# A change to a kernel

A Trainium2 kernel in raw Bass. Each change is traced through the code before it is run; then its result is given, and at the end why.

## The inputs

The reference program's inputs, by name, type and shape:

~~~text
x: float32 [6250, 128]
src: int32 [206250]
dst: int32 [206250]
edge_attr_64: float32 [206250, 64]
edge_weight: float32 [206250]
L0_gnn_Wk: float32 [128, 128]
L0_gnn_bk: float32 [128]
L0_gnn_Wm: float32 [128, 128]
L0_gnn_bm: float32 [128]
L0_gnn_Wq: float32 [128, 128]
L0_gnn_bq: float32 [128]
L0_gnn_W1: float32 [128, 128]
L0_gnn_b1: float32 [128]
L0_gnn_gamma: float32 [128]
L0_gnn_beta: float32 [128]
L0_gnn_W2: float32 [128, 128]
L0_gnn_b2: float32 [128]
L1_gnn_Wq: float32 [128, 128]
L1_gnn_bq: float32 [128]
L1_gnn_Wk: float32 [128, 128]
L1_gnn_bk: float32 [128]
L1_gnn_Wv: float32 [128, 128]
L1_gnn_bv: float32 [128]
L1_gnn_We: float32 [64, 8]
L1_gnn_be: float32 [8]
L1_gnn_Wo: float32 [128, 128]
L1_gnn_bo: float32 [128]
L2_gnn_W: float32 [4, 128, 32]
L2_gnn_a_src: float32 [4, 32, 1]
L2_gnn_a_dst: float32 [4, 32, 1]
L3_gnn_W1: float32 [128, 128]
L3_gnn_b1: float32 [128]
L3_gnn_W2: float32 [128, 128]
L3_gnn_b2: float32 [128]
~~~

## The kernel

This version passes the check below. Parts that the changes do not touch are left out, as marked.

~~~python
from contextlib import ExitStack
import concourse.bass as bass
from concourse import mybir
F32 = mybir.dt.float32
I32 = mybir.dt.int32
I16 = mybir.dt.int16
BF16 = mybir.dt.bfloat16
ALU = mybir.AluOpType
ACT = mybir.ActivationFunctionType
AX = mybir.AxisListType
P = 128
N, D, E = 6250, 128, 206250
# ... lines 13 to 18 left out
T = 1612
EP = P * T
K = 13
IT = T // K
assert EP >= E and T % (2 * K) == 0
PADN = 6271
assert N <= PADN < NPAD
NN = PADN // P + 1
# ... lines 27 to 38 left out
class Seq:
# ... lines 40 to 44 left out
    def value(self, k):
        return self.base + k if self.i is None else self.i * self.per + (self.base + k)
    def wait(self):
        self.eng.wait_ge(self.sem, self.value(self.k))
    def do(self, ins):
        self.did(ins)
        self.wait()
# ... lines 52 to 60 left out
def graph_layers_kernel(nc, A, out):
    with ExitStack() as ctx:
        def sb(name, shape, dt=F32):
            return ctx.enter_context(nc.sbuf_tensor(name, shape, dt))
        sems = {}
        def S(name):
            if name not in sems:
                sems[name] = ctx.enter_context(nc.semaphore(name))
            return sems[name]
# ... lines 70 to 73 left out
        def line(v):
            return Line(v, S("line_steps"), line_total)
        def dram(name, shape, dt=F32):
            return nc.dram_tensor(name, shape, dt).ap()
        psB = ctx.enter_context(nc.psum_tensor("psB", [P, 4, 512], F32))
        psR = ctx.enter_context(nc.psum_tensor("psR", [P, 4, 512], F32))
        psC = psR[:, 0:2, :].rearrange("p a b -> p (a b)")
        psA = psR[:, 2, :]
# ... lines 82 to 86 left out
        ident = sb("ident", [P, P])
        ones = sb("ones", [P, P])
        before = sb("before", [P, P])
        after = sb("after", [P, P])
# ... lines 91 to 100 left out
        bncol = sb("bncol", [P, 8])
        we_wide = sb("we_wide", [P, WE_AT + P])
        be_col = sb("be_col", [P, 1])
        wo_1 = sb("wo_1", [P, D])
        bo_1 = sb("bo_1", [P, D])
        w_2 = sb("w_2", [P, D + 8])
        avec = sb("avec", [P, 2, D])
        w3raw = sb("w3raw", [P, 2, D])
        w3t = sb("w3t", [P, 2, D])
        b3 = sb("b3", [P, 2, D])
        oth_i = [sb(f"oth_i{o}", [P, T + 2 * K], I32) for o in range(2)]
        restart = [sb(f"restart{o}", [P, IT, K + 1], BF16) for o in range(2)]
        ew = sb("ew", [P, T])
        endix = [sb(f"endix{o}", [P, NB], I32) for o in range(2)]
        spos = [sb(f"spos{o}", [P, NB], I32) for o in range(2)]
# ... lines 116 to 121 stand in the diff
        region = sb("region", [P, 2 * K * (WS + D)])
        rows_s = [region[:, b * K * WS:(b + 1) * K * WS].rearrange("p (t w) -> p t w", w=WS) for b in range(2)]
        rows_d = [region[:, 2 * K * WS + b * K * D:2 * K * WS + (b + 1) * K * D].rearrange("p (t w) -> p t w", w=D) for b in range(2)]
        ix_s = [sb(f"ix_s{b}", [P, K], I32) for b in range(2)]
        pay = [sb(f"pay{b}", [P, K, PW]) for b in range(2)]
        s_max = sb("s_max", [P, 8, K + 1])
        m_ext = sb("m_ext", [P, 8, K + 1])
        rst = sb("rst", [P, 8, K + 1])
        dd = sb("dd", [P, 8, K + 1])
        ww = sb("ww", [P, 8, K])
        WORK = 14900
        work = sb("work", [P, WORK])
        at = [0]
        def nb(g):
            return min(BPG, NN - g * BPG)
# ... lines 137 to 147 left out
        psrow = [w_view(K * 144) for _ in range(2)]
# ... lines 149 to 162 left out
        pcol_i = [sb(f"pcol_i{b}", [P, KE], I32) for b in range(2)]
# ... lines 164 to 166 left out
        eid_i = region[:, 2 * C:3 * C].bitcast(I32)
        HT = T // 2
        raw_src = region[:, 0:T].bitcast(I32)
        raw_dst = region[:, 2 * C:2 * C + T].bitcast(I32)
        same = region[:, 0:T]
        cmp_n = region[:, C:2 * C]
        seg_i = region[:, 3 * C:3 * C + T].bitcast(I32)
# ... lines 174 to 179 left out
        nid_i = sb("nid_i", [P, NB], I32)
        part_i = sb("part_i", [P, 8], I32)
        diag2 = sb("diag2", [P, 2, P])
        end_rows = [sb(f"end_rows{o}", [P, 2 * P]) for o in range(2)]
        ends_i = sb("ends_i", [P, 2], I32)
# ... lines 185 to 188 left out
        NB2 = IT // 2
# ... lines 190 to 192 left out
        nt_i = [sb(f"nt_i{o}", [P, NB2 + 1], I32) for o in range(2)]
# ... lines 194 to 211 left out
        next_i = sb("next_i", [P, 1], I32)
        flag_f = sb("flag_f", [P, 2])
        flag_i = sb("flag_i", [P, 1], I32)
# ... lines 215 to 221 left out
        src_rows = [work[:, 0:HT].bitcast(I16), work[:, HT:2 * HT].bitcast(I16), region[:, 2 * C + HT:2 * C + 2 * HT].bitcast(I16),
                    region[:, 3 * C + 2 * T:3 * C + 2 * T + HT].bitcast(I16), tab_flat[:, 0:HT].bitcast(I16)]
        pays = [pay0, hst2[:, :, :].rearrange("p j d -> p (j d)")[:, 0:KP * PW].rearrange("p (t w) -> p t w", w=PW)]
        payT = hst[:, :, :].rearrange("p j d -> p (j d)")[:, 0:PT * P].rearrange("p (k r) -> p k r", r=P)
        psrow_src = [stat[:, :, :, :].rearrange("p j a h -> p (j a h)")[:, b * K * 12:(b + 1) * K * 12] for b in range(2)]
        keys_dram = dram("keys_in", [2, P, C])
        sorted_dram = dram("keys_sorted", [2, P * C])
        pay_dram = dram("payload", [EP, PW])
        paya_dram = dram("payload_by_dst", [EP, PW])
        q0_t = dram("q0", [NN * P, D])
        k0_t = dram("k0", [NN * P, D])
        qm0_t = dram("qm0", [NN * P, 264])
        q1_t = dram("q1", [NN * P, D])
        kv1_t = dram("kv1", [NN * P, 2 * D])
# ... lines 236 to 241 stand in the diff
        edx_t = dram("start_ed2", [EP + NPAD, 4])
        class Pass:
            def __init__(self, name, H, dh, soft, tabs, tabd, near, W):
                self.name, self.H, self.dh, self.soft = name, H, dh, soft
                self.tabs, self.tabd, self.near, self.W = tabs, tabd, near, W
                self.o = 0 if name == "pB" else 1
                self.HF = near.shape[1] if near is not None else D
                self.made = 3 if near is not None else 2
                self.F = H * (dh + 1) if soft else D
                self.ps = dram(f"state_{name}", [EP + 1, W])
            def s(self, what):
# ... lines 253 to 258 stand in the diff
                hold = self.near is not None
                return {"free0": 1 + half, "free1": 1 + half, "prep": 3, "dotted": IT * hold, "steps": self.steps * IT,
                        "near_in0": 16 * half * hold, "near_in1": 16 * half * hold, "made": self.made * IT, "held": IT * hold,
                        "laid": 1 + IT, "carried": 1 + IT, "laid0": half, "laid1": half, "arg": exps, "decay": exps, "scanned": IT,
                        "sent0": 16 + 16 * half, "sent1": 16 + 16 * half, "ends_in0": 16 * nb_like(NG + 1 & ~1), "ends_in1": 16 * nb_like(NG | 1), "ends_ready": NG,
                        "carry_dve": 3 if self.soft else 1, "carry_pe": 3 if self.soft else 1, "carry_act": 4 * self.soft,
                        "head_in": 16 * hold, "prow_in": 16, "patched": 1,
                        "prow_out": 16}[what]
            def base(self, what):
                return sum(q.total(what) for q in passes[:passes.index(self)])
            def on(self, what, value):
                return self.s(what), value + self.base(what)
        PB = Pass("pB", H0, 0, True, k0_t, q0_t, qxb_t, 12)
        PA = Pass("pA", H0, 32, False, qm0_t, k0_t, qxa_t, D)
        P1 = Pass("p1", H1, 16, True, kv1_t, q1_t, qxa_t, 144)
        P2 = Pass("p2", H2, 32, True, h2_t, ed2_t, edx_t, 136)
# ... lines 275 to 280 stand in the diff
            q.maxima_ps = near_ps[:, 0:1024] if q.early else psC
            q.turned_ps = near_ps[:, 1024:2048] if q.early else near_ps[:, 0:1024]
        few = PB.F * (K + 1)
        PB.zt, PB.prod = spare(0, D * (K + 1)), spare(1792, K * D).rearrange("p (t f) -> p t f", f=D)
        PB.bv, PB.abig, PB.st = [spare(8448 + i * few, few) for i in range(3)]
        PB.psrow = psrow_src
        PB.steps, PB.needs = 9, [("spread_out", 16 * NN)]
        PA.steps, PA.needs = 6, [("edges_ready", 1), ("qm_out", 16 * NG), ("spread_out", 32 * NN)]
        P1.steps, P1.needs = 8, [("j1_out0", 32 * (NG + 1 >> 1)), ("j1_out1", 32 * (NG >> 1))]
        P2.steps, P2.needs = 11, [("j2_out0", 32 * (NG + 1 >> 1)), ("j2_out1", 32 * (NG >> 1))]
        P3.steps, P3.needs = 3, [("j3_out", 16 * NG)]
        PB.started = [("spread_out", 16 * NN)]
        PA.started = [("spread_out", 32 * NN)]
        SCATTER = [16 * nb_like(NG + 1 & ~1), 16 * nb_like(NG | 1)]
        P1.started = [(f"scat_out{b}", SCATTER[b]) for b in range(2)]
# ... lines 296 to 301 left out
        def constants_pool(g):
            g.memset(ident[:, :], 0.0).then_inc(S("c_fill"), 1)
# ... lines 304 to 313 left out
            g.affine_select(out=ident[:, :], in_=ident[:, :], compare_op=ALU.not_equal, fill=1.0, base=0,
# ... lines 315 to 334 left out
        def zeros_chunk_sp(sp, i):
            c = 2 * K // 2
            sp.dma_start(qxa_t[0:EP, :].rearrange("(p r) w -> p (r w)", p=P)[:, bass.ds(i * (2 * K * D), 2 * K * D)].rearrange("p (r w) -> p r w", w=2 * D),
                         zero_t[:, 0:2 * D].unsqueeze(1).to_broadcast([P, c, 2 * D])).then_inc(S("zeroed_a"), 16)
        def padding_dve(v):
            nc.vector.memset(X.bitcast(I32), PADN).then_inc(S("padded"), 1)
            nc.vector.memset(Y.bitcast(I32), PADN).then_inc(S("padded"), 1)
            nc.vector.memset(xsb[:, N // P:NB, :], 0.0).then_inc(S("padded"), 1)
            nc.vector.memset(next_i[:, :], PADN).then_inc(S("padded"), 1)
            nc.vector.memset(eps_t[:, :], EPS).then_inc(S("padded"), 1)
            nc.vector.memset(ctz[:, :], 0.0).then_inc(S("dummies"), 1)
            for o in range(2):
                nc.vector.memset(oth_i[o][:, T:T + 2 * K], 0).then_inc(S("dummies"), 1)
# ... lines 348 to 353 left out
            nc.vector.memset(seg_i[PAD_ROW:P, PAD_COL:T], PADN).then_inc(S("dummies"), 1)
            nc.vector.memset(oth_i[1][PAD_ROW:P, PAD_COL:T], PADN).then_inc(S("dummies"), 1)
# ... lines 356 to 365 left out
            q = line(v)
# ... lines 367 to 375 left out
        def loads_sp(sp):
# ... lines 377 to 387 left out
            for name, dst in (("src", X), ("dst", Y)):
                d = dst.bitcast(I32)
# ... lines 390 to 419 left out
            for q in passes:
                sp.dma_start(q.ps[EP:EP + 1, :], ctz[:, 0:q.W]).then_inc(S("dummy_rows"), 16)
            edges_in(sp, (("dst", seg_i), ("src", oth_i[1])), S("edges_in"))
        NLOADS = 6 + 6 + 3 + 3 + 3 + 2 + 1 + 6
        NDUMMY = 5
        def keys_dve(v):
            v.wait_ge(S("ends_in"), 96)
            v.wait_ge(S("consts"), CONSTS)
            q = line(v)
            srcs, dsts = X.bitcast(I32), Y.bitcast(I32)
            kb, ka = keyin[0].bitcast(I32), keyin[1].bitcast(I32)
# ... lines 431 to 450 left out
        def flag_dve(v):
            q = line(v)
# ... lines 453 to 456 left out
        def unsorted(eng):
            eng.wait_ge(S("keys_made"), 3)
            return eng.value_load(flag_i[0:1, 0:1], min_val=0, max_val=1)
# ... lines 460 to 497 left out
        def sort_dve(v, o):
# ... lines 499 to 511 left out
            def flip_signed(to, a, uppers, j):
                (t0, t1), ((lo0, _), (lo1, _)) = pairs_by_sign(to, j), pairs_by_sign(a, j)
                (_, hi0), (_, hi1) = pairs_by_sign(uppers, j)
# ... lines 515 to 571 left out
        def sort_act(act, o, lp):
            for back in range(2):
                turn = 2 * (lp - 1) + back
                for h in range(2):
# ... lines 576 to 580 left out
                    nc.scalar.copy(to, a).then_inc(S("sort_uppers"), 1)
        def sort_pe(pe, o, lp):
            n = sum(range(1, LOGC + 1)) + sum(range(1, lp)) + LOGC * (lp - 1)
            for back in range(2):
# ... lines 585 to 588 left out
                for h in range(2):
                    pe.wait_ge(S("sort_steps"), o * SORT_STEPS + steps[h])
                    for c in range(C // P):
                        if (c // 4 % 2 if back and lp > 1 else c // 8) == h:
                            ins = nc.tensor.transpose(sum_ps[:, c * P:(c + 1) * P], keys[:, c * P:(c + 1) * P], ident[:, :])
# ... lines 594 to 606 left out
        def proj_on(nm, what, value):
            before = "j1 j2 j3".split().index(nm)
            return S("proj_" + what), value + before * (NG + (what in ("tr", "ht")))
        def norm_dve(v, nm, g, q=None):
# ... lines 611 to 620 left out
        def factors_dve(v, nm, g):
            q = line(v)
# ... lines 623 to 639 left out
        def take_dve(v, nm, ncol, g):
            n, b = nb(g), g % 2
            v.wait_ge(*proj_on(nm, "mm", g + 1))
            if g > 1:
                v.wait_ge(S(f"{nm}_out{b}"), 32 * (g // 2))
                v.wait_ge(S(f"scat_out{b}"), SCATTERED.index(nm) * SCATTER[b] + 16 * nb_like(g))
# ... lines 646 to 651 left out
        def proj_turn_pe(pe, nm, g):
            pe.wait_ge(*proj_on(nm, "norm", g + 1))
            pe.wait_ge(*proj_on(nm, "ht", g + 1))
            for j in range(nb(g)):
                ins = nc.tensor.transpose(psA[:, j * P:(j + 1) * P], hst[:, j, :], ident[:, :])
# ... lines 657 to 664 left out
        def proj_act(act, nm, g):
# ... lines 666 to 668 left out
            nc.scalar.copy(hT[:, 1, 0:nb(g) * P], psA[:, 0:nb(g) * P]).then_inc(S("proj_ht"), 1)
        def proj_sp(sp, nm, tabs):
            for g in range(NG):
                sp.wait_ge(*proj_on(nm, "norm" if nm == "j3" else "tab", g + 1))
                for t, a, z in tabs:
                    src = blocks(h3_all, g) if nm == "j3" else tabs2[g % 2][:, 0:nb(g), a:z]
                    sp.dma_start(rows_of(t, g), src).then_inc(S("j3_out" if nm == "j3" else f"{nm}_out{g % 2}"), 16)
        def beside_sort_dve(v):
            flag_dve(v)
            q = line(v)
# ... lines 679 to 705 left out
        def proj0_sort_act(act):
# ... lines 707 to 710 left out
            for g in range(NG):
# ... lines 712 to 714 left out
                nc.scalar.copy(hT[:, 0, :], psB[:, 3, :]).then_inc(S("ht0"), 1)
# ... lines 716 to 726 left out
                nc.scalar.copy(near_qk[:, :, g * BPG:g * BPG + n, :], psB[:, 0:2, 0:n * D].rearrange("p k (j d) -> p k j d", d=D))
                nc.scalar.copy(tab_m[g % 2][:, 0:n, :], psB[:, 2, 0:n * D].rearrange("p (j d) -> p j d", d=D)).then_inc(S("tab0"), 1)
            for lp in range(len(BEFORE_GROUP) + 1, LOGP + 1):
                sort_act(act, 0, lp)
        def proj0_sort_pe(pe):
            pe.wait_ge(S("act_made"), 2 * NB + 5)
            for g in range(NG):
# ... lines 734 to 736 left out
                for j in range(BPG):
                    ins = nc.tensor.transpose(psB[:, 3, j * P:(j + 1) * P], hst[:, j, :], ident[:, :])
# ... lines 739 to 764 left out
        def scatter_pool(g_, nm, a, z, t):
            for g in range(NG):
                g_.wait_ge(*proj_on(nm, "tab", g + 1))
                for j in range(nb(g)):
                    k = g * BPG + j
                    g_.indirect_dma_start(t, bass.IndirectOffsetOnAxis(ap=spos[1][:, k:k + 1], axis=0), tabs2[g % 2][:, j, a:z], None)\
# ... lines 771 to 780 left out
        def dst_act(act, again):
# ... lines 782 to 786 left out
            def do(ins):
                did(ins)
                act.wait_ge(S("dst_steps"), steps[0])
# ... lines 790 to 794 left out
            did(nc.scalar.copy(seg16[1].bitcast(I16), seg_i))
            did(nc.scalar.copy(segf[1], seg_i))
            do(nc.scalar.copy(head_i[1][:, :], seg_i[:, 0:1]))
# ... lines 798 to 800 left out
            did(nc.scalar.mul(diag2[:, 0, :], ident[:, :], segf[1][:, 0:1]))
            do(nc.scalar.mul(diag2[:, 1, :], ident[:, :], segf[1][:, T - 1:T]))
            act.wait_ge(S("dst_rows"), again + 1)
            do(nc.scalar.copy(end_rows[1][:, :], psB[:, 0, 0:2 * P]))
# ... lines 805 to 810 left out
            did(nc.scalar.copy(nt_i[1][:, 0:NN], nt_q[1][:, 0:NN]))
# ... lines 812 to 817 left out
        def dst_pool(g_, again):
# ... lines 819 to 821 left out
            for j in range(NN):
                if j >= 4:
                    g_.wait_ge(S("nt_counted"), again * NN + j - 3)
                g_.indirect_dma_start(dst_rows[j % 4], None, keyrow_t[1], bass.IndirectOffsetOnAxis(ap=nt_i[1][:, j:j + 1], axis=0))\
# ... lines 826 to 833 left out
        def again_sp(sp):
            sp.wait_ge(S("nt_counted"), NN)
            sp.dma_start(raw_dst, sorted_dram[1, 0:EP].bitcast(I32).rearrange("(p t) -> p t", t=T)).then_inc(S("raw_in"), 16)
            sp.wait_ge(S("raw_in"), 16)
        def again_dve(v):
# ... lines 839 to 843 left out
            q.do(nc.vector.tensor_scalar(oth_i[1][:, 0:T], raw_dst, 0x3FFFF, 0, ALU.bitwise_and, ALU.bitwise_or))
# ... lines 845 to 855 left out
        def src_sp(sp):
            sp.dma_start(raw_src, sorted_dram[0, 0:EP].bitcast(I32).rearrange("(p t) -> p t", t=T)).then_inc(S("raw_in"), 16)
            sp.wait_ge(S("tables_made"), 2)
            sp.dma_start(keyrow_t[0], seg16[0].bitcast(I16)).then_inc(S("keyrow_out"), 16)
        def src_pe(pe):
            pe.wait_ge(S("tables_made"), 1)
            nc.tensor.matmul(psC[:, 0:2 * P], ones[:, :], diag2[:, :, :].rearrange("p a b -> p (a b)"), start=True, stop=True).then_inc(S("ends_rows"), 1)
            for g in range(NG):
# ... lines 864 to 867 left out
                if g == DST_AT:
                    pe.wait_ge(S("nt_cum"), g + 2)
                    nc.tensor.matmul(psA[:, 0:NN], down1[:, :], nt_c[1][:, 1:NN + 1], start=True, stop=False)
                    nc.tensor.matmul(psA[:, 0:NN], wrap1[:, :], nt_c[1][:, 0:NN], start=False, stop=True).then_inc(S("nt_prev"), 1)
# ... lines 872 to 878 left out
        def src_pool(g_):
# ... lines 880 to 882 left out
            for g in range(NG + ROWS_LEAD):
                if g < NG:
                    for j in range(g * BPG, g * BPG + nb(g)):
# ... lines 886 to 890 left out
                        g_.indirect_dma_start(src_rows[j % 5], None, keyrow_t[0], bass.IndirectOffsetOnAxis(ap=nt_i[0][:, j:j + 1], axis=0))\
# ... lines 892 to 894 left out
                if g >= ROWS_LEAD:
                    k = g - ROWS_LEAD
                    g_.wait_ge(S("nodes_ready"), k + 1)
                    for j in range(k * BPG, k * BPG + nb(k)):
                        g_.indirect_dma_start(qxb_t, bass.IndirectOffsetOnAxis(ap=spos[0][:, j:j + 1], axis=0), near_qk[:, 0, j, :], None).then_inc(S("spread_out"), 16)
        def spread_dst_pool(g_):
            g_.wait_ge(S("zeroed_a"), 16 * (IT // 2))
            for j in range(NN):
                g_.indirect_dma_start(qxa_t, bass.IndirectOffsetOnAxis(ap=spos[1][:, j:j + 1], axis=0), near_qk[:, 1, j, :], None).then_inc(S("spread_out"), 16)
# ... lines 904 to 919 left out
        def src_dve(v):
            q = line(v)
# ... lines 922 to 931 left out
            for h in range(2):
                q.did(nc.vector.tensor_scalar(diag2[:, h, :], ident[:, :], ends_f[:, h:h + 1], None, ALU.mult))
# ... lines 934 to 950 left out
            def rest_of_keys():
                q.did(nc.vector.tensor_copy(head_i[0][:, :], seg_i[:, 0:1]))
                q.did(nc.vector.tensor_scalar(oth_i[0][:, 0:T], raw_src, 0x1FFF, 0, ALU.bitwise_and, ALU.bitwise_or))
# ... lines 954 to 956 left out
            def dst_begins():
                v.wait_ge(S("nt_prev"), DST_AT + 2)
                begins_dve(v, q, 1, 0, NN, psA[:, 0:NN])
# ... lines 960 to 971 left out
        def masks_dve(v, q, o):
            seg, first, last = segf[o], end_rows[o][:, 0:P], end_rows[o][:, P:2 * P]
# ... lines 974 to 978 left out
            q.did(nc.vector.scalar_tensor_tensor(out=contT[o][:, :], in0=first, scalar=seg[:, T - 1:T], in1=after[:, :],
                                                 op0=ALU.is_equal, op1=ALU.mult))
            q.do(nc.vector.scalar_tensor_tensor(out=bias2[o][:, :], in0=last, scalar=seg[:, 0:1], in1=before[:, :],
# ... lines 982 to 985 left out
        def payload_in(sp, c):
# ... lines 987 to 996 left out
            for j, (a, z, k) in enumerate(parts):
# ... lines 998 to 1001 left out
                sp.dma_start(attrs[b][a:z, 0:k, :], A["edge_attr_64"][bass.ds(r, n), :].rearrange("(p t) w -> p t w", t=k)).then_inc(done, 16)
                sp.dma_start(pcol_i[b][a:z, 0:k], A["src"][bass.ds(r, n)].rearrange("(p t) -> p t", t=k)).then_inc(done, 16)
                sp.dma_start(pcol_f[b][a:z, 0:k], A["edge_weight"][bass.ds(r, n)].rearrange("(p t) -> p t", t=k)).then_inc(done, 16)
        def payload_out(sp, c):
            sp.wait_ge(S("pay_made"), c + 1)
            for t in (pay_dram, paya_dram):
                sp.dma_start(t[bass.ds(c * (P * KE), P * KE), :].rearrange("(p t) w -> p (t w)", t=KE), pays[c % 2][:, 0:KE, :].rearrange("p t w -> p (t w)")).then_inc(S(f"pay_out{c % 2}"), 16)
        PAY_AT = KE // 2 * P
        pay_ps = sum_ps[:, PAY_AT:PAY_AT + PT * P].rearrange("p (k r) -> p k r", r=P)
        def payload_pe(pe):
            def back(c):
                pe.wait_ge(S("pay_copied"), 2 * c + 2)
                for k in range(PT):
                    ins = nc.tensor.transpose(pay_ps[:, k, :], payT[:, k, :], ident[:, :])
                ins.then_inc(S("pay_mm"), 1)
            pe.wait_ge(*PB.on("prep", 3))
            for c in range(NPAY):
# ... lines 1019 to 1021 left out
                for u in range(KE // 2):
                    ins = nc.tensor.transpose(sum_ps[:, u * P:(u + 1) * P],
                                              attrs[c % 2][:, 2 * u:2 * u + 2, :].rearrange("p a w -> p (a w)"), ident[:, :])
# ... lines 1025 to 1037 left out
        def payload_act(act, c):
            if c < NPAY:
                act.wait_ge(S("attr_tr"), c + 1)
            if c:
                act.wait_ge(S("pay_mm"), 2 * c)
                nc.scalar.copy(pays[(c - 1) % 2][:, :, 2:10].rearrange("p (k t) w -> p k t w", k=PT),
# ... lines 1044 to 1048 left out
            nc.scalar.copy(attrT[:, :, :].rearrange("p a b -> p (a b)"), sum_ps[:, 0:PAY_AT])\
# ... lines 1050 to 1052 left out
            nc.scalar.copy(pays[b][:, 0:KE, 0:1].rearrange("p t w -> p (t w)"), pcol_i[b][:, :]).then_inc(S("pay_cols"), 1)
            nc.scalar.copy(pays[b][:, 0:KE, 1:2].rearrange("p t w -> p (t w)"), pcol_f[b][:, :]).then_inc(S("pay_cols"), 1)
            act.wait_ge(S("pay_cols"), c * 2 + 2)
            act.sem_inc(S("attr_free"), 1)
        def paysort_pool(g_):
            for b in range(2):
                g_.wait_ge(S(f"pay_out{b}"), 16 * NPAY)
            with g_.Fori(0, IT // 2) as i:
                for b in range(2):
# ... lines 1062 to 1064 left out
                    g_.tensor_copy(ix_s[b][:, :], oth_i[1][:, bass.ds(i * (2 * K) + b * K, K)]).then_inc(S(f"paya_ix{b}"), 1)
                    g_.wait_ge(S(f"paya_ix{b}"), i + 1)
                    g_.sem_inc(S("pool_go"), 1)
                    for k in range(K):
                        g_.indirect_dma_start(pay[b][:, k, :], None, pay_dram, bass.IndirectOffsetOnAxis(ap=ix_s[b][:, k:k + 1], axis=0))\
                          .then_inc(S(f"paya_in{b}"), 16)
        def paysort_dve(v):
            for b in range(2):
                v.sem_inc(S(f"paya_cols{b}"), 1)
            with v.Fori(0, IT // 2) as i:
                for b in range(2):
                    v.wait_ge(S(f"paya_in{b}"), i * (16 * K) + 16 * K)
                    cols = bass.ds(i * (2 * K) + b * K, K)
                    nc.vector.tensor_copy(oth_i[1][:, cols], pay[b][:, :, 0]).then_inc(S(f"paya_cols{b}"), 1)
                    nc.vector.tensor_copy(ew[:, cols], pay[b][:, :, 1]).then_inc(S(f"paya_cols{b}"), 1)
            for b in range(2):
                v.wait_ge(S(f"paya_cols{b}"), IT + 1)
        def weights_sp(sp):
            sp.wait_ge(S("ew_padded"), 1)
            edges_in(sp, (("edge_weight", ew),), S("ew_in"))
        def paysort_sp(sp):
            for b in range(2):
                sp.sem_inc(S(f"paya_out{b}"), 16)
            with sp.Fori(0, IT // 2) as i:
                for b in range(2):
                    sp.wait_ge(S(f"paya_in{b}"), i * (16 * K) + 16 * K)
                    sp.dma_start(paya_dram.rearrange("(p t) w -> p t w", t=T)[:, bass.ds(i * (2 * K) + b * K, K), :],
                                 pay[b][:, :, :]).then_inc(S(f"paya_out{b}"), 16)
            for b in range(2):
                sp.wait_ge(S(f"paya_out{b}"), 16 * (IT // 2) + 16)
        def pass_pool(g_, q):
            wd_s = q.tabs.shape[1]
            for nm in q.needs:
# ... lines 1098 to 1112 stand in the diff
            return a[:, 0:f * (K + 1)].rearrange("p (f t) -> p f t", t=K + 1)
        def head_rows(q, at=0):
            base = near_ps[:, D * (K + 1):] if q is PB else sum_ps[:, HEADS_AT:]
            return base[:, at:at + q.H * (K + 1)].rearrange("p (h t) -> p h t", t=K + 1)
        def weights_at(q, b):
            if q is P3:
                return near_ps[:, b * 512:b * 512 + K]
            return sum_ps[:, HEADS_AT:HEADS_AT + q.H * K].rearrange("p (h t) -> p h t", t=K)
        def decay_at(q, b):
            return q.abig if q is PB or q is P3 and b else q.bv
        def terms(q):
            return f_by_t(q.bv if q is PB else sum_ps, q.F)
        def pass_dve(v, q):
            H, dh, F, HF = q.H, q.dh, q.F, q.HF
            f2 = lambda a: a.rearrange("p h t -> p (h t)")
# ... lines 1128 to 1139 left out
            for b in range(2):
                nc.vector.tensor_copy(ix_s[b][:, :], oth_i[q.o][:, b * K:(b + 1) * K]).then_inc(q.s(f"free{b}"), 1)
# ... lines 1142 to 1144 left out
                nc.vector.tensor_tensor_scan(near_ps[:, 0:m], near_ps[:, 0:m], q.zt[:, 0:m], 0.0, ALU.mult, ALU.add).then_inc(q.s("held"), 1)
            def half(i, b, last):
                c = Seq(v, q.s("steps"), q.base("steps") + b * q.steps, i, 2 * q.steps)
                t0 = i * (2 * K) + b * K
                cols = bass.ds(t0, K)
                rs, rd = rows_s[b], rows_d[b]
                n = i * 2 + b
                s = head_rows(q)[:, :, 1:K + 1]
                def carried():
                    v.wait_ge(*q.on("carried", n + 1))
                def leave():
                    if q is P1:
                        c.wait()
                        v.sem_inc(q.s(f"free{b}"), 1)
                        return
# ... lines 1160 to 1166 stand in the diff
                    nc.vector.tensor_tensor(q.prod, rs[:, :, 0:D], hv[:, :, 1:K + 1].rearrange("p f t -> p t f"), ALU.mult).then_inc(q.s("dotted"), 1)
                    v.wait_ge(*q.on("dotted", n + 1))
                    if q is not PB:
                        carried()
                    c.did(nc.vector.tensor_reduce(s.rearrange("p h t -> p t h"), q.prod.rearrange("p t (h d) -> p t h d", h=H), AX.X, ALU.add))
                if q is PB:
                    leave()
                if q is PA:
                    c.wait()
                    c.did(nc.vector.tensor_tensor(heads(ww, q), s, rs[:, :, 2 * D:2 * D + H].rearrange("p t h -> p h t"), ALU.subtract))
                if q is P1:
                    v.wait_ge(S(f"bias_in{b}"), i * 16 + 16)
                    c.wait()
                    c.do(nc.vector.scalar_tensor_tensor(out=s, in0=s, scalar=float(dh) ** -0.5, in1=pay[b][:, :, 2:2 + H].rearrange("p t h -> p h t"),
# ... lines 1181 to 1188 left out
                if q.soft:
# ... lines 1190 to 1195 left out
                    if q is P1:
                        v.wait_ge(q.own("restarts"), n + 2)
                    else:
                        c.did(nc.vector.tensor_copy(rsh[:, :, 1:K + 1], restart[q.o][:, bass.ds(n, 1), 1:K + 1].to_broadcast([P, H, K])))
# ... lines 1200 to 1206 left out
                if q.soft or q is PA:
                    c.wait()
                    v.sem_inc(q.s("arg"), 1)
                    if not last:
                        hold_rows(n + 1)
                    elif q.early:
                        maxima_dve(v, q, line(v))
# ... lines 1214 to 1217 left out
                if q is P3:
# ... lines 1219 to 1239 left out
            for i in range(IT // 2 - 1):
                for b in range(2):
                    half(i, b, False)
            for b in range(2):
                half(IT // 2 - 1, b, b == 1)
        def near_rows_act(act, q, i, b):
# ... lines 1246 to 1249 left out
            nc.scalar.copy(f_by_t(q.zt, q.HF)[:, :, 1:K + 1].rearrange("p f t -> p t f"), rows_d[b][:, :, :].rearrange("p t w -> p (t w)")[:, 0:K * q.HF].rearrange("p (t f) -> p t f", f=q.HF))\
              .then_inc(q.s("made"), 1)
        def near_start_act(act, q, i, b):
            n = i * 2 + b
            if isinstance(i, int) and i == 0 and b == 0:
                act.wait_ge(*q.on("head_in", 16))
                nc.scalar.copy(f_by_t(q.zt, q.HF)[:, :, 0:1], head[:, 0:q.HF].unsqueeze(2)).then_inc(q.s("made"), 1)
            else:
                act.wait_ge(*q.on("dotted", n))
                nc.scalar.copy(f_by_t(q.zt, q.HF)[:, :, 0:1], f_by_t(near_ps, q.HF)[:, :, K:K + 1]).then_inc(q.s("made"), 1)
            act.wait_ge(*q.on("made", n * 3 + 2))
            nc.scalar.activation(f_by_t(near_ps, q.HF), restart[q.o][:, bass.ds(n, 1), :].to_broadcast([P, q.HF, K + 1]), ACT.Exp).then_inc(q.s("made"), 1)
        def plain_decay_act(act, q, i, b):
            n = i * 2 + b
            return nc.scalar.activation(f_by_t(decay_at(q, b), q.F), restart[q.o][:, bass.ds(n, 1), :].to_broadcast([P, q.F, K + 1]), ACT.Exp)
        def restarts_act(act, q, n):
            nc.scalar.copy(heads(rst, q)[:, :, 1:K + 1], restart[q.o][:, bass.ds(n, 1), 1:K + 1].to_broadcast([P, q.H, K])).then_inc(q.own("restarts"), 1)
        def next_rows_act(act, q, i, b):
            nc.scalar.copy(ix_s[b][:, :], oth_i[q.o][:, bass.ds(i * (2 * K) + b * K + 2 * K, K)]).then_inc(q.own(f"next{b}"), 1)
        def weighted_act(act, q, i, b):
            nc.scalar.copy(weights_at(q, b), cnt[:, bass.ds(i * (2 * K) + b * K, K)]).then_inc(q.s("made"), 1)
            plain_decay_act(act, q, i, b).then_inc(q.s("made"), 1)
        def pass_act(act, q):
# ... lines 1273 to 1278 left out
            def two(i, last):
                for b in range(2):
                    n = i * 2 + b
                    final = last and b
                    if q.near is not None and q is not PB and not final:
                        near_start_act(act, q, i + b, 1 - b)
                    if q is P1 and not last:
# ... lines 1286 to 1303 left out
                    if q.near is not None and not last:
# ... lines 1305 to 1308 left out
                    act.wait_ge(*q.on(f"sent{b}", i * 16 + 16))
                    pr = q.psrow[b][:, 0:K * W].rearrange("p (t w) -> p t w", w=W)
                    if q is P1:
                        nc.scalar.copy(head_rows(q)[:, :, 0:1], heads(m_ext, q)[:, :, K:K + 1])
                    nc.scalar.copy(bvh.rearrange("p h j t -> p (h j) t")[:, :, 0:1], stv[:, :, K:K + 1]).then_inc(q.s("carried"), 1)
                    ins = nc.scalar.copy(pr[:, :, 0:F], stv[:, :, 1:K + 1].rearrange("p f t -> p t f"))
                    if q.soft:
                        ins = nc.scalar.copy(pr[:, :, F:F + H], heads(m_ext, q)[:, :, 1:K + 1].rearrange("p h t -> p t h"))
                    if q is PB:
                        ins = nc.scalar.copy(pr[:, :, F + H:F + H + 1].rearrange("p t w -> p (t w)"), cnt[:, bass.ds(i * (2 * K) + b * K, K)])
# ... lines 1319 to 1321 left out
            if q is P1:
                for b in range(2):
                    act.sem_inc(q.own(f"next{b}"), 1)
                nc.scalar.copy(head_rows(q)[:, :, 0:1], heads(m_ext, q)[:, :, K:K + 1]).then_inc(q.own("restarts"), 1)
# ... lines 1326 to 1330 left out
            else:
                weighted_act(act, q, 0, 0)
            for i in range(IT // 2 - 1):
                two(i, False)
            two(IT // 2 - 1, True)
            if q is PB:
                payload_act(act, NPAY)
        def pass_store(sp, q, i, b):
            sp.wait_ge(*q.on(f"laid{b}", i + 1))
            sp.dma_start(q.ps[0:EP, :].rearrange("(p t) w -> p (t w)", t=T)[:, bass.ds(i * (2 * K * q.W) + b * K * q.W, K * q.W)],
                         q.psrow[b][:, 0:K * q.W]).then_inc(q.s(f"sent{b}"), 16)
        def bias_load(sp, n, b):
            sp.dma_start(pay[b][:, :, :].rearrange("p t w -> p (t w)"),
                         paya_dram.rearrange("(p t) w -> p (t w)", t=T)[:, bass.ds(n * (2 * K * PW) + b * K * PW, K * PW)])\
              .then_inc(S(f"bias_in{b}"), 16)
# ... lines 1346 to 1351 stand in the diff
            if q.near is not None:
                for nm in q.started:
                    sp.wait_ge(S(nm[0]), nm[1])
            for b in range(2):
                if q.near is not None:
                    near_load(sp, q, 0, b)
                if q is P1:
                    bias_load(sp, 0, b)
            def two(i, last):
                if q is PB:
                    zeros_chunk_sp(sp, i)
                for b in range(2):
                    if not last and q.near is not None:
                        sp.wait_ge(*q.on("made", i * 6 + (3 * b + 1)))
                        near_load(sp, q, i + 1, b)
                    if not last and q is P1:
                        sp.wait_ge(S(f"bias_used{b}"), i + 1)
                        bias_load(sp, i + 1, b)
                    if q is PB and not b and i + 2 < NPAY:
                        payload_in(sp, i + 2)
                    if q is PB and b and i:
                        payload_out(sp, i - 1)
                    pass_store(sp, q, i, b)
                if q is PB and last:
                    payload_out(sp, i)
            if q is PB:
                payload_in(sp, 0)
                payload_in(sp, 1)
            peeled = 2 if q is PB else 1
            for i in range(IT // 2 - peeled):
                two(i, False)
            for i in range(IT // 2 - peeled, IT // 2):
                two(i, i == IT // 2 - 1)
        def maxima_dve(v, q, c):
            dw = q.dwide[:, 0:q.H * P].rearrange("p (h r) -> p h r", h=q.H)
            c.do(nc.vector.tensor_tensor(dw, ident[:, :].unsqueeze(1).to_broadcast([P, q.H, P]),
                                         heads(m_ext, q)[:, :, K:K + 1].to_broadcast([P, q.H, P]), ALU.mult))
            v.sem_inc(q.s("carry_dve"), 1)
        def carry_dve(v, q):
            H, dh, F = q.H, q.dh, q.F
            c = line(v)
            stv = q.st[:, 0:F * (K + 1)].rearrange("p (f t) -> p f t", t=K + 1)
            if not q.early:
                v.wait_ge(*q.on("laid", IT + 1))
# ... lines 1396 to 1435 left out
        def carry_pool(g_, q):
            for b in range(2):
                g_.wait_ge(*q.on(f"sent{b}", 16 * (IT // 2) + 16))
            at = bass.IndirectOffsetOnAxis(ap=patch_i[q.o][:, 0:1], axis=0)
# ... lines 1440 to 1442 left out
        def carry_pe(pe, q):
# ... lines 1444 to 1452 left out
            for h in range(H):
                ins = nc.tensor.transpose(q.turned_ps[:, h * P:(h + 1) * P], q.wwide[:, h * P:(h + 1) * P], ident[:, :])
# ... lines 1455 to 1462 left out
        def carry_act(act, q):
# ... lines 1464 to 1469 left out
            nc.scalar.copy(q.dwide[:, 0:n], q.turned_ps[:, 0:n]).then_inc(q.s("carry_act"), 1)
# ... lines 1471 to 1473 left out
        def ends_pool(g_, q):
            g_.wait_ge(*q.on("prow_out", 16))
            g_.wait_ge(S("dummy_rows"), 16 * NDUMMY)
            for g in range(NG + 1):
                if g < NG:
                    for j in range(g * BPG, g * BPG + nb(g)):
                        g_.indirect_dma_start(ends(q)[:, j, :], None, q.ps, bass.IndirectOffsetOnAxis(ap=endix[q.o][:, j:j + 1], axis=0))\
# ... lines 1481 to 1507 left out
        def bias_dve(v, b, q=None):
            (q or line(v)).do(nc.vector.tensor_tensor(xsb[:, :, :], xsb[:, :, :], b[:, :].unsqueeze(1).to_broadcast([P, NB, D]), ALU.add))
        def end0_dve(v):
            c = line(v)
# ... lines 1512 to 1542 left out
        def end0_pe(pe):
            for g in range(NG):
# ... lines 1545 to 1547 left out
                for j in range(nb(g)):
                    ins = nc.tensor.transpose(psA[:, j * P:(j + 1) * P], ends(PA)[:, g * BPG + j, :], ident[:, :])
# ... lines 1550 to 1568 left out
        def end0_act(act):
            for g in range(NG):
                n = nb(g) * P
                act.wait_ge(S("e0_tr"), g + 1)
                nc.scalar.copy(hT[:, 0, 0:n], psA[:, 0:n]).then_inc(S("e0_at"), 1)
# ... lines 1574 to 1634 left out
        def end1_pe(pe):
            def turn(g):
                pe.wait_ge(S("e1_steps"), g * 3 + 3)
                for j in range(nb(g)):
                    ins = nc.tensor.transpose(psD[:, j * P:(j + 1) * P], vals[:, j, :], ident[:, :])
# ... lines 1640 to 1659 left out
        def end1_act(act):
            def turned(g):
                act.wait_ge(S("end_tr"), g + 2)
                nc.scalar.copy(hT[:, 0, 0:nb(g) * P], psD[:, 0:nb(g) * P]).then_inc(S("end_at"), 1)
# ... lines 1664 to 1670 left out
        def weights3_pe(pe):
            pe.wait_ge(S("loaded"), 16 * NLOADS)
            pe.wait_ge(S("consts"), CONSTS)
            for j in range(2):
                ins = nc.tensor.transpose(psA[:, j * P:(j + 1) * P], w3raw[:, j, :], ident[:, :])
            ins.then_inc(S("pe_made"), 1)
            pe.wait_ge(S("act_made"), 2 * NB + 3)
        def weights3_act(act):
            act.wait_ge(S("pe_made"), 2)
            nc.scalar.copy(w3t[:, :, :].rearrange("p a b -> p (a b)"), psA[:, 0:2 * P]).then_inc(S("act_made"), 1)
        def end3_dve(v):
            q = P3
            q3 = line(v)
# ... lines 1684 to 1709 left out
        def end3_pe(pe):
            for g in range(NG):
                pe.wait_ge(S("e3_factors"), g * 2 + 2)
                for u, t in ((0, hst), (1, tab)):
                    for j in range(nb(g)):
                        ins = nc.tensor.transpose(psB[:, u, j * P:(j + 1) * P], t[:, j, 0:D], ident[:, :])
# ... lines 1716 to 1723 left out
        def end3_act(act):
            for g in range(NG):
                n = nb(g) * P
                act.wait_ge(S("end_tr"), g + (NG + 2))
                nc.scalar.copy(hT[:, :, 0:n], psB[:, 0:2, 0:n]).then_inc(S("end_at"), 1)
        def end3_sp(sp):
            sp.wait_ge(S("j3_out"), 16 * NG)
            sp.wait_ge(*P3.on("laid", IT + 1))
# ... lines 1732 to 1743 left out
        def _(sp):
# ... lines 1745 to 1748 left out
                sort_sp(sp, 1)
                again_sp(sp)
            with sp.If(unsorted(sp) < 1):
                sp.sem_inc(S("keyrow_out"), 16)
                sp.sem_inc(S("raw_in"), 16)
            src_sp(sp)
            pass_sp(sp, PB)
            stats_sp(sp)
            for b in range(2):
                sp.wait_ge(S(f"pay_out{b}"), 16 * NPAY)
            with sp.If(unsorted(sp) > 0):
                paysort_sp(sp)
            pass_sp(sp, PA)
            with sp.If(unsorted(sp) < 1):
# ... lines 1763 to 1772 stand in the diff
            constants_pool(g_)
            dst_pool(g_, 0)
            with g_.If(unsorted(g_) > 0):
                dst_pool(g_, 1)
            src_pool(g_)
            pass_pool(g_, PB)
            spread_dst_pool(g_)
            carry_pool(g_, PB)
            ends_pool(g_, PB)
            with g_.If(unsorted(g_) > 0):
                paysort_pool(g_)
            pass_pool(g_, PA)
            carry_pool(g_, PA)
            ends_pool(g_, PA)
# ... lines 1787 to 1794 left out
            pass_pool(g_, P3)
            carry_pool(g_, P3)
            ends_pool(g_, P3)
        @block.vector
        def _(v):
            padding_dve(v)
            keys_dve(v)
            sort_dve(v, 0)
            with v.If(unsorted(v) > 0):
                sort_dve(v, 1)
                again_dve(v)
            src_dve(v)
            pass_dve(v, PB)
            carry_dve(v, PB)
            stats_dve(v)
            with v.If(unsorted(v) > 0):
                paysort_dve(v)
# ... lines 1812 to 1817 stand in the diff
            pass_dve(v, P1)
            carry_dve(v, P1)
            end1_dve(v)
            pass_dve(v, P2)
            carry_dve(v, P2)
            end2_dve(v)
            with v.If(unsorted(v) < 1):
                v.wait_ge(S("ew_in"), 48)
            pass_dve(v, P3)
            carry_dve(v, P3)
            end3_dve(v)
        @block.scalar
        def _(act):
            norm0_act(act)
            weights3_act(act)
            dst_act(act, 0)
            proj0_sort_act(act)
            with act.If(unsorted(act) > 0):
                for lp in range(1, LOGP + 1):
                    sort_act(act, 1, lp)
                again_act(act)
            with act.If(unsorted(act) < 1):
                no_again_act(act)
# ... lines 1841 to 1846 stand in the diff
            pass_act(act, P1)
            carry_act(act, P1)
            end1_act(act)
            pass_act(act, P2)
            carry_act(act, P2)
            end2_act(act)
            pass_act(act, P3)
            carry_act(act, P3)
            end3_act(act)
        @block.tensor
        def _(pe):
            flag_pe(pe)
            weights3_pe(pe)
            dst_pe(pe, 0)
            proj0_sort_pe(pe)
            with pe.If(unsorted(pe) > 0):
                for lp in range(1, LOGP + 1):
                    sort_pe(pe, 1, lp)
                dst_pe(pe, 1)
# ... lines 1866 to 1871 stand in the diff
            end1_pe(pe)
            carry_pe(pe, P2)
            carry_pe(pe, P3)
            end3_pe(pe)
_INS = ["x", "src", "dst", "edge_attr_64", "edge_weight",
        "L0_gnn_Wk", "L0_gnn_bk", "L0_gnn_Wm", "L0_gnn_bm", "L0_gnn_Wq", "L0_gnn_bq", "L0_gnn_W1", "L0_gnn_b1",
        "L0_gnn_gamma", "L0_gnn_beta", "L0_gnn_W2", "L0_gnn_b2",
        "L1_gnn_Wq", "L1_gnn_bq", "L1_gnn_Wk", "L1_gnn_bk", "L1_gnn_Wv", "L1_gnn_bv", "L1_gnn_We", "L1_gnn_be", "L1_gnn_Wo", "L1_gnn_bo",
        "L2_gnn_W", "L2_gnn_a_src", "L2_gnn_a_dst", "L3_gnn_W1", "L3_gnn_b1", "L3_gnn_W2", "L3_gnn_b2"]
def kernel(**inputs):
    import numpy as _np
    import concourse.bacc as _bacc
    from concourse import mybir as _mybir
    from concourse.bass_utils import run_bass_kernel_spmd as _run
    nc = _bacc.Bacc("TRN2", target_bir_lowering=False, num_devices=1)
    arrays, args = {}, {}
    for name in _INS:
        a = _np.ascontiguousarray(inputs[name])
        arrays[f"in_{name}_dram"] = a
        args[name] = nc.dram_tensor(f"in_{name}_dram", a.shape, _mybir.dt.from_np(a.dtype), kind="ExternalInput").ap()
# ... lines 1892 to 1895 left out
~~~

## The check

Each version is built for the chip and then run in the instruction-level simulator with its race detector on. The run must end, and the outputs must be finite and agree with the reference within bounds. A version can fail by a data race, a semaphore race, a deadlock, NaN or inf, wrong values, a read of memory that it has not written, or a refusal by the build. The simulator fills memory that was never written with NaN and refuses most reads of bytes that still belong to an earlier tile.

## Change 1, to the kernel above

~~~diff
--- before.py
+++ after.py
@@ -116,6 +116,8 @@
         head_i = [sb(f"head_i{o}", [P, 1], I32) for o in range(2)]
         patch_i = [sb(f"patch_i{o}", [P, 1], I32) for o in range(2)]
         head = sb("head", [P, D])
+        numbers_f = sb("numbers_f", [P, IT // 4])
+        numbers_i = sb("numbers_i", [IT // 4, P], I32)
         bias2 = [sb(f"bias2_{o}", [P, P]) for o in range(2)]
         contT = [sb(f"contT{o}", [P, P]) for o in range(2)]
         WS = 264
@@ -236,6 +238,8 @@
         h2_t = dram("h2", [NN * P, D + 4])
         ed2_t = dram("ed2", [NN * P, 4])
         x3_t = dram("x3", [NN * P, D])
+        numbers_t = dram("numbers_ahead", [IT // 4, P], I32)
+        ahead_t = dram("rows_ahead", [IT // 4, P, 264])
         keyrow_t = [dram(f"keyrow{o}", [P, T], I16) for o in range(2)]
         qxb_t = dram("start_rows_by_src", [EP + NPAD, D])
         qxa_t = dram("start_rows_by_dst", [EP + NPAD, D])
@@ -253,6 +257,9 @@
                 return S(f"pass_{what}")
             def own(self, what):
                 return S(f"{self.name}_{what}")
+            def rows(self, b, value):
+                i = passes.index(self)
+                return S(f"rows{b}_{i % 3}"), value + (i // 3) * 16 * K * (IT // 2)
             def total(self, what):
                 half = IT // 2
                 exps = IT if self.soft or self is PA else 0
@@ -275,6 +282,7 @@
         P3 = Pass("p3", 1, D, False, x3_t, None, None, D)
         passes = [PB, PA, P1, P2, P3]
         for q in passes:
+            q.ahead = q is P3
             q.bv, q.abig, q.st, q.psrow, q.zt, q.prod = bv, abig, st, psrow, zt, prod
             q.early = q in (P1, P2)
             q.dwide, q.wwide = (zt[:, 0:1024], prod_flat[:, 0:1024]) if q.early else (work[:, 0:1024], work[:, 1024:2048])
@@ -1098,15 +1106,26 @@
                 g_.wait_ge(S(nm[0]), nm[1])
             if q.near is not None:
                 g_.indirect_dma_start(head[:, 0:q.HF], None, q.tabd, bass.IndirectOffsetOnAxis(ap=head_i[q.o][:, 0:1], axis=0)).then_inc(q.s("head_in"), 16)
-            with g_.Fori(0, IT // 2) as i:
+            def pair(i, short):
                 for b in range(2):
                     g_.wait_ge(*q.on(f"free{b}", i + 1))
                     if q is P1:
                         g_.wait_ge(q.own(f"next{b}"), i + 1)
                     g_.sem_inc(S("pool_go"), 1)
-                    for k in range(K):
+                    for k in range(K - (short and b)):
                         g_.indirect_dma_start(rows_s[b][:, k, 0:wd_s], None, q.tabs, bass.IndirectOffsetOnAxis(ap=ix_s[b][:, k:k + 1], axis=0))\
-                          .then_inc(q.own(f"rows{b}"), 16)
+                          .then_inc(q.rows(b, 0)[0], 16)
+            if q.ahead:
+                pair(0, False)
+                pair(1, False)
+                with g_.Fori(1, IT // 4) as j:
+                    pair(j * 2, False)
+                    pair(j * 2 + 1, True)
+            else:
+                with g_.Fori(0, IT // 2) as i:
+                    pair(i, False)
+        def gathered(q, i, b):
+            return 16 * (K * (i + 1) - (b * ((i + 1) // 2 - 1) if q.ahead and i > 0 else 0))
         def heads(t, q):
             return t[:, 0:q.H, :]
         def f_by_t(a, f):
@@ -1160,7 +1179,9 @@
                     c.did(nc.vector.tensor_copy(ix_s[b][:, :], oth_i[q.o][:, bass.ds(t0 + 2 * K, K)]))
                     c.wait()
                     v.sem_inc(q.s(f"free{b}"), 1)
-                v.wait_ge(q.own(f"rows{b}"), i * (16 * K) + 16 * K)
+                v.wait_ge(*q.rows(b, gathered(q, i, b)))
+                if q.ahead and b and i % 2 and i > 1:
+                    v.wait_ge(S("ahead_in"), 16 * (i // 2))
                 if q.near is not None:
                     v.wait_ge(*q.on("held", n + 1))
                 if q in (PB, PA, P1):
@@ -1346,6 +1367,49 @@
         def near_load(sp, q, i, b):
             sp.dma_start(rows_d[b][:, :, :].rearrange("p t w -> p (t w)")[:, 0:K * q.HF],
                          q.near[0:EP, :].rearrange("(p t) w -> p (t w)", t=T)[:, bass.ds(i * (2 * K * q.HF) + b * K * q.HF, K * q.HF)]).then_inc(q.s(f"near_in{b}"), 16)
+        LAST = 4 * K - 1
+        PART = P // 4
+        def numbers_dve(v):
+            line(v).do(nc.vector.tensor_copy(numbers_f[:, :], oth_i[1][:, LAST:T:4 * K]))
+            v.sem_inc(S("numbers"), 1)
+            v.wait_ge(S("numbers"), 3)
+        def numbers_pe(pe):
+            pe.wait_ge(S("numbers"), 1)
+            nc.tensor.transpose(psA[0:IT // 4, 0:P], numbers_f[:, :], ident[:, :]).then_inc(S("numbers"), 1)
+        def numbers_act(act):
+            act.wait_ge(S("numbers"), 2)
+            nc.scalar.copy(numbers_i[:, :], psA[0:IT // 4, 0:P]).then_inc(S("numbers"), 1)
+        def numbers_sp(sp):
+            sp.wait_ge(S("numbers"), 3)
+            sp.dma_start(numbers_t, numbers_i[:, :]).then_inc(S("numbers"), 16)
+            sp.wait_ge(S("numbers"), 19)
+        def rows_ahead_sp(sp, q, j, part):
+            a = part * PART
+            numbers = nc.values_load_multi_w_load_instructions(numbers_t[j:j + 1, a:a + PART],
+                                                               engines=(mybir.EngineType.SP,), min_val=0, max_val=PADN)[1]
+            for r in range(PART):
+                sp.dma_start(ahead_t[j, a + r:a + r + 1, 0:q.tabs.shape[1]], q.tabs[bass.ds(numbers[r], 1), :]).then_inc(S("rows_ahead"), 16)
+        def ahead_in_sp(sp, q, j):
+            sp.wait_ge(S("rows_ahead"), j * (16 * P))
+            sp.wait_ge(*q.on("free1", j * 2 + 2))
+            wd = q.tabs.shape[1]
+            sp.dma_start(rows_s[1][:, K - 1, 0:wd], ahead_t[j, :, 0:wd]).then_inc(S("ahead_in"), 16)
+        def pass_ahead_sp(sp, q):
+            for b in range(2):
+                sp.sem_inc(q.s(f"sent{b}"), 16)
+            for nm in q.needs:
+                sp.wait_ge(S(nm[0]), nm[1])
+            def four(j, first, last):
+                for part in range(4):
+                    if part == 2 and not first:
+                        ahead_in_sp(sp, q, j)
+                    if not last:
+                        rows_ahead_sp(sp, q, j + 1, part)
+                    pass_store(sp, q, j * 2 + part // 2, part % 2)
+            four(0, True, False)
+            for j in range(1, IT // 4 - 1):
+                four(j, False, False)
+            four(IT // 4 - 1, False, True)
         def pass_sp(sp, q):
             for b in range(2):
                 sp.sem_inc(q.s(f"sent{b}"), 16)
@@ -1763,10 +1827,11 @@
                 weights_sp(sp)
             proj_sp(sp, "j1", [(q1_t, 0, D), (kv1_t, D, 3 * D)])
             pass_sp(sp, P1)
+            numbers_sp(sp)
             proj_sp(sp, "j2", [(h2_t, 0, D + 4), (ed2_t, D + 4, D + 8)])
             pass_sp(sp, P2)
             proj_sp(sp, "j3", [(x3_t, 0, D)])
-            pass_sp(sp, P3)
+            pass_ahead_sp(sp, P3)
             end3_sp(sp)
         @block.gpsimd
         def _(g_):
@@ -1812,6 +1877,7 @@
             with v.If(unsorted(v) < 1):
                 nc.vector.memset(ew[PAD_ROW:P, PAD_COL:T], 0.0).then_inc(S("ew_padded"), 1)
             v.sem_inc(S("edges_ready"), 1)
+            numbers_dve(v)
             pass_dve(v, PA)
             carry_dve(v, PA)
             end0_dve(v)
@@ -1841,6 +1907,7 @@
             src_act(act)
             pass_act(act, PB)
             carry_act(act, PB)
+            numbers_act(act)
             pass_act(act, PA)
             carry_act(act, PA)
             end0_act(act)
@@ -1866,6 +1933,7 @@
             src_pe(pe)
             payload_pe(pe)
             carry_pe(pe, PB)
+            numbers_pe(pe)
             carry_pe(pe, PA)
             end0_pe(pe)
             carry_pe(pe, P1)
~~~

### Trace

1. The diff, hunk by hunk.
   - Two SBUF tensors are added: `numbers_f` [128, 31] F32 and `numbers_i` [31, 128] I32.
   - Two DRAM tensors are added: `numbers_t` [31, 128] and `ahead_t` [31, 128, 264].
   - `Pass.rows` renames the gather semaphores to `rows{b}_{i % 3}` with a base.
   - `q.ahead` is set for P3 only.
   - `pass_pool` gets `pair`, and P3 gathers 12 rows instead of 13 on some half steps. `gathered` gives the matching count.
   - `half` waits on `rows` and, for P3, on `ahead_in`.
   - New functions: `numbers_dve/pe/act/sp` (semaphore `numbers`, PSUM `psA`), `rows_ahead_sp`, `ahead_in_sp`, `pass_ahead_sp` (semaphores `rows_ahead`, `ahead_in`).
   - Calls are put into the SP, vector, scalar and tensor streams, and `pass_sp(sp, P3)` is replaced.

2. Sizes. IT = 1612/13 = 124, so IT // 4 = 31. `LAST` = 51 and `oth_i[1][:, 51:1612:52]` names columns 51, 103, ..., 1611, which is 31 of them and matches `numbers_f`. For pair i = 2j+1, b = 1, k = 12 the column is (2j+1)·26 + 13 + 12 = 52j + 51. The picked column is the gather that is left out. SBUF growth is 124 + 512 bytes per partition, which is small.

3. Who writes the numbers? On the vector engine `numbers_dve` follows either branch and the `edges_ready` increment. `paysort_dve` ends with waits on `paya_cols` at IT+1 = 125 = 1 + 2·62, so its copies have landed. The sorted branch's producers of `oth_i[1]` are partly left out. Values up to 6271 are exact in fp32, and the scalar copy converts them back to int32.

4. `psA` for the transpose: [128, 31] in, [31, 128] fp32 out, inside one bank (psR bank 2). PE waits for `numbers` 1, ACT for 2, DVE and SP for 3. On the scalar engine `payload_act(act, NPAY)` and `carry_act(PB)` come before in order, and DVE holds pass PA back until 3. No printed access to that bank runs beside it.

5. Semaphore `numbers`: 1 (DVE), 2 (PE), 3 (ACT), then a DMA adds 16 and SP waits for 19. Could DVE's wait for 3 be met by the DMA's part counts? SP issues that DMA only after its own wait for 3, so ACT's increment always came first. The Trainium skill's DMA page wants a DMA semaphore dedicated and zero at first use, which this one is not; still 19 needs all 16 on top of the 3, so the wait is exact.

6. `rows` bases. PB and P2 share `rows{b}_0`, PA and P3 share `rows{b}_1`, P1 has `rows{b}_2`. The base is 16·13·62 = 12896, exactly what PB or PA adds. P2 and P3 start behind `needs` that follow the earlier pass, so no old wait is still open.

7. P3 gather counts for b = 1. Pool: pairs 0, 1, 2 give 13 each and pair 3 gives 12, in all 51. `gathered(q, 3, 1)` = 16·(13·4 − (4//2 − 1)) = 16·51. For i = 4 it is 16·(65 − 1) = 16·64, and the pool's 51 + 13 = 64. For i = 61 it is 16·(806 − 30), against 30 short pairs. For b = 0 nothing is subtracted. `half` is called with Python integers, so `i % 2` and `i > 1` are decided at build time.

8. `ahead_in`: DVE waits for 16·(i // 2) at i = 3, 5, ..., 61, that is 16 to 480. SP issues it for j = 1 to 30. Is the target free? SP waits for `free1` at 2j + 2, the same value that the pool waits for at pair 2j + 1. This closes as the gathers do. The next `ahead_in` needs `free1` two pairs on, so only one is in flight.

9. Deadlock? In `four(j)` the wait on `free1` stands after the stores of pair 2j and before the stores of pair 2j+1. It needs DVE's half (2j, 1), which needs nothing that SP issues later. Stores use `sent` with the initial 16. No cycle is seen in the printed lines.

10. Bounds: `x3_t` has 49·128 = 6272 rows and `max_val=PADN` is 6271. Each row DMA moves [1, 128] to [1, 128]. `numbers_t` has been waited for at 19. The Trainium skill does not say how many registers SP has or the largest semaphore value; `rows_ahead` reaches 30·2048 = 61440.

11. `rows_ahead`: which DMAs does its wait count? `ahead_in_sp` has `sp.wait_ge(S("rows_ahead"), j * (16 * P))`, and every row DMA of every j adds 16 to this one semaphore.
    - `four(0, True, False)` issues the rows of j = 1: 4 parts of 32, in all 128 DMAs, total 2048.
    - `four(1, ...)`: part 0 calls `rows_ahead_sp(sp, q, 2, 0)`, 32 DMAs; part 1 issues 32 more. Only then, at part 2, `ahead_in_sp(sp, q, 1)` waits for 2048.
    - Increments issued by then: 2048 + 64·16 = 3072. So by its count alone the wait for 2048 could be met while up to 1024 of the counts of j = 1 are missing, their place taken by j = 2's rows.

12. Does anything else order j = 1's rows before that wait? Between them stand `pass_store` waits on `laid0` and `laid1`; the pass's own computation at pairs 0 to 2 does not read `ahead_t`. No other wait names `rows_ahead`. The register loads of `numbers_t` depend on `numbers` only. All row DMAs are issued on SP, but the DMA page says that completion is not FIFO per issuing engine, and that two DMAs in flight sharing one semaphore can let a wait for k pass early. Issue order alone therefore does not close this.

13. Middle trip j = 15: issued 15·2048 + 1024 and waited for 15·2048, the same gap. Last trip j = 30: `last` is True, no rows are issued, and the wait for 61440 is exact. So by count alone 29 of the 30 waits are open to increments of the wrong DMAs. If such a wait were met early, the read that follows, `ahead_t[j, :, 0:wd]`, would be unordered with the writes of `ahead_t[j, a + r]`, so a data race on DRAM hangs on the same question.

14. The other DMA waits shown keep their counts exact: `bias_in` is issued again only after `bias_used`, `sent` after `laid`, and outputs are split by parity as `_out0`/`_out1`. `rows_ahead` alone has later increments running before an intermediate wait.

15. Weighing. Counts, columns, bases and order of the new streams agree. The one doubt is the wait on `rows_ahead`, which by count alone increments of the next group can help to meet at j = 1 already. The counts hold on every schedule; stale data, if nothing else orders the rows, would depend on timing. The forecast is a semaphore race, with the data race on `ahead_t` as the second reading. What remains for a pass is another order of the row DMAs, not found above.

Verdict before the run: it fails with a semaphore race (chance of passing: 20 in 100).

### Result

The version passed the check. It also gave the right result on a Trainium2 chip.

## Why change 1 passed

A near version failed with a data race:

~~~text
PsumBankConflict: PSUM bank conflict (core 0): DVE WRITE(psR) and the earlier PE WRITE(psR) both use PSUM bank 6, partitions 0-31, and nothing orders them: the earlier instruction is PE instruction #1817 and engine DVE is only synchronized with PE instructions through #1816.
Prior Instruction I-94566 :  PE Matmult wait:S[numbers]>=1 out=[dt.float32@psR_set+1024:[[2048, 31], [1, 128]]] in=[dt.float32@ident_set:[[128, 128], [1, 128]], dt.float32@numbers_f_set:[[31, 128], [1, 31]]] start_tensor_calc=True stop_tensor_calc=True is_transpose=True tile_size=(128, 32) tile_position=(0, 0)  update:S[numbers]++1
[cut]
~~~

From that version to this one:

~~~diff
--- before.py
+++ after.py
@@ -1373,4 +1373,5 @@
             line(v).do(nc.vector.tensor_copy(numbers_f[:, :], oth_i[1][:, LAST:T:4 * K]))
             v.sem_inc(S("numbers"), 1)
+            v.wait_ge(S("numbers"), 3)
         def numbers_pe(pe):
             pe.wait_ge(S("numbers"), 1)
~~~

The riskiest place is the PSUM bank that `numbers_pe` writes. `psA` is `psR[:, 2, :]`, and psB's four banks come first, so it is bank 6, as the message prints. The transpose runs on PE beside the vector engine, which goes on to pass PA and writes psR as well. Nothing else printed makes DVE wait for that transpose before pass PA begins.

The line that keeps it right is `v.wait_ge(S("numbers"), 3)` in `numbers_dve`. The values 1, 2, 3 come from DVE, PE and ACT in a chain, so 3 means that the transpose has written bank 6 and that `numbers_act` has read it. Only then does `pass_dve(v, PA)` begin.

The near version lacks just this line. Its message names the transpose (PE Matmult, `wait:S[numbers]>=1`, output `psR_set+1024`, 31 partitions) and a DVE write to psR in bank 6, with DVE synchronized only through PE instruction #1816, one before it. Which DVE instruction it is, the cut message does not show; likely an early write of pass PA. The PSUM page gives the rule: two engines on one bank and quadrant must be kept apart, by bank and not by address.

The gather counts also agree: `gathered(q, 3, 1)` is 16·51, against 16 for each of 13+13+13+12 gathers.

The trace in hindsight. Steps 11 to 13 went wrong as a forecast. The arithmetic holds: before the wait for 2048, 3072 has been issued. Step 12 did not follow `laid1` back to `sent1`: ACT raises `laid1` for pair 2 only after its wait on `sent1` shows the store of pair 1, b = 1, complete, and SP issued that store behind all rows of j = 1. The run passed, so the simulator did not object; its reason is not shown.

By that DMA page the same chain holds on the chip: each engine's increment for the store lands only after every earlier write from that engine, the rows of j among them.

Step 4 closed the bank with "No printed access to that bank runs beside it", and rested partly on DVE waiting for 3. That reason was right, but it did not name the line as the sole guard. Step 13's "29 of the 30" is right by count alone; the chain through `sent1` and `laid1` covers each of them.

To carry over. When a small PE job borrows a PSUM bank between two phases, check that every engine touching that bank in the next phase waits for the job's last access. Judge a shared DMA semaphore with intermediate waits separately for the checker and for the chip.
